# A change to a kernel

A Trainium2 kernel in raw Bass. Each change is traced through the code before it is run; then its result is given, and at the end why.

## The inputs

From the reference program:

~~~python
kernel_name = 'mk_gps_d1_gnn_r8_198a88'
~~~

The reference program's inputs, by name, type and shape:

~~~text
x: float32 [6250, 256]
src: int32 [206250]
dst: int32 [206250]
edge_attr_16: float32 [206250, 16]
L0_gnn_W1: float32 [256, 256]
L0_gnn_b1: float32 [256]
L0_gnn_W2: float32 [256, 256]
L0_gnn_b2: float32 [256]
L0_gnn_eps: float32 [1]
L0_mix_Wq: float32 [256, 256]
L0_mix_Wkv: float32 [512, 256]
L0_mix_Wproj: float32 [256, 256]
L0_mix_bproj: float32 [256]
L0_ffn_W_ih: float32 [1024, 256]
L0_ffn_W_hh: float32 [1024, 256]
L0_ffn_b_ih: float32 [1024]
L0_ffn_b_hh: float32 [1024]
L0_ffn_W_lin: float32 [2, 256]
L0_ffn_b_lin: float32 [2]
L0_ffn_fw_att: float32 [1, 256]
L0_ffn_bw_att: float32 [1, 256]
~~~

## The kernel

This version passes the check below. Parts that the changes do not touch are left out, as marked.

~~~python
from contextlib import ExitStack
import concourse.bass as bass
from concourse import mybir
F32 = mybir.dt.float32
BF16 = mybir.dt.bfloat16
I32 = mybir.dt.int32
ALU = mybir.AluOpType
ACT = mybir.ActivationFunctionType
AX = mybir.AxisListType.X
ds = bass.ds
P = 128
N, D = 6250, 256
E = 206250
TP = 125
NT = N // TP
BN = 250
NB = N // BN
EPS = 1e-5
XCH = 5
XT = NT // XCH
EB = 2048
EJ = EB // P
NS = -(-E // EB)
ETAIL = E - (NS - 1) * EB
WIN = 128
WSHIFT = 7
G4 = 4 * D
LS = 50
CH = N // LS
HC = 2 * CH
TOL2 = float(2.0 ** -16) ** 2
COUNT_FROM_ONE = ("m_mm", "pj_ps", "step_done", "pool_tick", "xt_A", "xt_agg", "pj_act", "h_v", "so_act", "k_v", "q_v",
                  "mix_st", "pass_mm", "pre_st0", "pre_st1", "pre_used0", "pre_used1")
BIG = 12800
def build(nc, a, out):
    x, src, dst = a["x"], a["src"], a["dst"]
    xn_d = nc.dram_tensor("xn_rows", (N + 1, D), F32).ap()
    mix_d = nc.dram_tensor("x_plus_mix", (NB, P, 2 * BN), F32).ap()
    pre_d = nc.dram_tensor("gates_of_x", (LS, P, 4 * HC), F32).ap()
    win_d = nc.dram_tensor("windows", (NS, 2), I32).ap()
    with ExitStack() as ctx:
        def sb(name, cols, dt=F32, parts=P):
            return ctx.enter_context(nc.sbuf_tensor(name, [parts, cols], dt))
        def sem(name):
            return ctx.enter_context(nc.semaphore(name))
        bufA, bufB, bufC = sb("bufA", BIG), sb("bufB", BIG), sb("bufC", BIG)
        x_rows = bufA[0:TP, 0:NT * D].rearrange("p (t d) -> p t d", d=D)
        xnT = bufA[:, 0:2 * N].rearrange("p (c n) -> p c n", c=2)
        ls_in = bufA[:, 0:LS * HC].rearrange("p (t c j) -> p t c j", c=2, j=CH)
        cum = bufA[:, 0:2 * (N + 1)].rearrange("p (c n) -> p c n", c=2)
        raw_ih = bufB[:, 0:8 * D].rearrange("p (m d) -> p m d", d=D)
        raw_hh = bufB[:, 8 * D:16 * D].rearrange("p (m d) -> p m d", d=D)
        raw_q = bufB[:, 16 * D:18 * D].rearrange("p (m d) -> p m d", d=D)
        raw_kv = bufB[:, 18 * D:22 * D].rearrange("p (m d) -> p m d", d=D)
        raw_p = bufB[:, 22 * D:24 * D].rearrange("p (m d) -> p m d", d=D)
        agg = bufB[:, :].rearrange("p (c n) -> p c n", c=2)
        hs = bufB[:, 0:(LS + 1) * HC].rearrange("p (t c j) -> p t c j", c=2, j=CH)
        pre_out = [bufB[:, 256 + v * 4 * HC:256 + (v + 1) * 4 * HC].rearrange("p (g n) -> p g n", g=4) for v in range(2)]
        pre_in = [bufA[:, v * 4 * HC:(v + 1) * 4 * HC].rearrange("p (g n) -> p g n", g=4) for v in range(2)]
        dst_i = bufC[0:NS, 0:EB].bitcast(I32)
        src_i = bufC[0:NS, EB:2 * EB].bitcast(I32)
        dst_f = bufC[0:NS, 2 * EB:3 * EB]
        src_f = bufC[0:NS, 3 * EB:4 * EB]
        gath = bufC[:, 0:2 * EJ * D].rearrange("p (u j d) -> p u j d", u=2, d=D)
        onehot = bufC[:, 2 * EJ * D:2 * EJ * D + EJ * WIN].rearrange("p (j w) -> p j w", w=WIN)
        x1T = bufC[:, 0:2 * N].rearrange("p (c n) -> p c n", c=2)
        wih, whh = sb("wih", 2 * G4), sb("whh", 2 * G4)
        wq, wk, wv, wp = (sb(n, 2 * D) for n in ("wq", "wk", "wv", "wp"))
        wihv, whhv = (w[:, :].rearrange("p (k o) -> p k o", k=2) for w in (wih, whh))
        wqv, wkv, wvv, wpv = (w[:, :].rearrange("p (k o) -> p k o", k=2) for w in (wq, wk, wv, wp))
        rel_buf = sb("rel_buf", EJ * NS)
        relT = rel_buf[:, :].rearrange("p (j s) -> p j s", j=EJ)
        w1v, w2v = (rel_buf[:, v * 2 * D:(v + 1) * 2 * D].rearrange("p (k o) -> p k o", k=2) for v in range(2))
        src_buf = sb("src_buf", EJ * NS, I32)
        srcT = src_buf[:, :].rearrange("p (j s) -> p j s", j=EJ)
        whb = [src_buf[:, c * G4 // 2:(c + 1) * G4 // 2].bitcast(BF16) for c in range(2)]
        idx = sb("idx", 2 * EJ, I32)[:, :].rearrange("p (u j) -> p u j", u=2)
        ident = sb("ident", P)
        iota_f, pass_off = sb("iota_f", WIN), sb("pass_off", N // WIN + 2)
        ones = sb("ones", P)
# ... lines 81 to 95 left out
        eps_ln = sb("eps_ln", 1)
        mn, mx = sb("mn", 1), sb("mx", 1)
        win_i = sb("win_i", 4, I32)
        win_row = sb("win_row", 2 * NS, I32, 1)
        tick = sb("tick", 32)
        ctxb = sb("ctxb", 2 * P)[:, :].rearrange("p (a n) -> p a n", a=2)
        ksb = sb("ksb", 2 * P)[:, :].rearrange("p (a n) -> p a n", a=2)
        worst, good, flag = sb("worst", 1), sb("good", 1), sb("flag", 1, I32)
        scr = sb("scr", 3072)
        bias_f = scr[0:8, 0:4 * P].rearrange("p (a n) -> p a n", a=4)
        iota_i = scr[:, 512:512 + WIN].bitcast(I32)
        pass_i = scr[:, 768:768 + N // WIN + 2].bitcast(I32)
        zrow = scr[0:1, 1024:1024 + D]
        xr_s = [scr[0:TP, u * 256:u * 256 + D] for u in range(2)]
# ... lines 110 to 119 left out
        rs = wp[:, 0:BN]
        tg_c = [scr[:, 512 * v:512 * v + 2 * HC].rearrange("p (a n) -> p a n", a=2) for v in (0, 1)]
        s_if = scr[:, 1024:1024 + 2 * HC].rearrange("p (a n) -> p a n", a=2)
        s_o, th = scr[:, 1536:1536 + HC], scr[:, 1536 + HC:1536 + 2 * HC]
        prod = scr[:, 2048:2048 + 2 * HC].rearrange("p (a n) -> p a n", a=2)
        init_c = scr[:, 2560:2560 + HC].rearrange("p (c j) -> p c j", c=2)
        h_low = scr[:, 2816:2816 + HC].bitcast(BF16).rearrange("p (u c j) -> p u c j", u=2, c=2)
        pre_kept = [[w[:, 0:2 * HC].rearrange("p (g n) -> p g n", g=2) for w in pair] for pair in ((wq, wk), (wv, wp))]
        dif = src_buf[:, G4:G4 + 4 * (CH - 1)].bitcast(F32).rearrange("p (a j) -> p a j", a=4)
        lg0, gsel = [scr[:, v * BN:(v + 1) * BN] for v in range(2)], scr[:, 512:512 + BN]
        suf, res = part[2:4], part[4:6]
        outs = [w[0:TP, :].rearrange("p (t d) -> p t d", d=D) for w in (wq, wk)]
        psum = ctx.enter_context(nc.psum_tensor("psum", [P, 8, 512], F32))
        def bank(b, c=2, w=BN, parts=P):
            return psum[0:parts, b, 0:c * w].rearrange("p (c n) -> p c n", c=c)
        S = {n: sem(n) for n in (
            "ld_edges", "ld_w", "ld_w12", "ld_small", "ld_bias", "src_filled", "ident_ok", "const_ok", "const_v",
            "edge_v", "rel_ok", "win_st", "win_ok", "tr_ps", "tr_sb", "ln_v", "ln_std", "ln_r", "std_act", "eps_v", "xn_ok", "xn_st", "filled",
            "bias_v", "bias_mv", "agg_zero",
            "idx_ok", "pool_tick", "gat0", "gat1", "oh_ok", "pass_mm", "agg_v", "step_done",
            "xr_ld0", "xr_ld1", "xt_ps", "xt_agg", "xt_slot", "xt_A", "k_ps", "k_neg", "k_act", "q_neg", "k_v", "m_mm",
            "ctx_sb", "ctx_z", "ctx_ps", "ctx_v",
            "q_ps", "q_act", "q_v", "nd_ps", "nd_v", "pj_ps", "pj_act", "mix_st", "x2_ld0", "x2_ld1",
            "y1_ps", "y1_act", "mx_ld0", "mx_ld1", "y2_ps", "x1_v", "mean_ps", "xc_v", "sq_act", "var_ps", "var_v", "xs_v",
            "st_v", "g_mm", "i_mm", "f_mm", "o_mm", "si_act", "sf_act", "so_act", "prod_v", "c_v", "th_act", "h_v",
            "sw_d", "sw_v", "cnt_mm", "flag_v", "w_low", "pre_mm", "kept_v", "pre_st0", "pre_st1", "pre_ld0", "pre_ld1", "pre_used0", "pre_used1",
            "pe_swept", "lin_v", "lg_mm", "lg_act", "lg_g", "lg_v", "cum_v", "suf_act", "t_v", "out_mm", "out_act", "out_st0", "out_st1")}
        ld_x = [sem(f"ld_x{q}") for q in range(XCH)]
        groups = []
        for g in range(EJ // 4):
            groups.append(([dst_f[:, (4 * g + j) * P:(4 * g + j + 1) * P] for j in range(4)], NS,
                           relT[:, 4 * g:4 * g + 4, :], "edge"))
        for g in range(EJ // 4):
            groups.append(([src_f[:, (4 * g + j) * P:(4 * g + j + 1) * P] for j in range(4)], NS,
                           srcT[:, 4 * g:4 * g + 4, :], "edge"))
        for raw, m0, w in ((raw_kv, 0, wkv), (raw_kv, 2, wvv), (raw_q, 0, wqv), (raw_p, 0, wpv)):
            groups.append(([raw[:, m0 + m, k * P:(k + 1) * P] for k in range(2) for m in range(2)], P,
                           w[:, :, :].rearrange("p k (m o) -> p (k m) o", m=2), "w"))
        for raw, w in ((raw_ih, wihv), (raw_hh, whhv)):
            for k in range(2):
                for mg in range(2):
                    groups.append(([raw[:, 4 * mg + m, k * P:(k + 1) * P] for m in range(4)], P,
                                   w[:, k, mg * 512:(mg + 1) * 512].rearrange("p (m o) -> p m o", m=4), "w"))
        def gnn_schedule(e, step):
            with e.Fori(0, NT // 2) as i:
                for u in range(2):
                    step(2 * i + u, u, "tile", 2 * i + u)
            step(None, None, "context", None)
            with e.Fori(0, (NB - 1) // 2) as i:
                for v in range(2):
                    step(NT + 4 * i + 2 * v, 0, "block", 2 * i + v, v)
                    step(NT + 4 * i + 2 * v + 1, 1, None, None)
            step(NT + 2 * NB - 2, 0, "block", NB - 1, 0)
            for s in range(NT + 2 * NB - 1, NS):
                step(s, s % 2, None, None)
        GATE_ORDER = (2, 0, 1, 3)
        def skewed(e, iteration, stages):
            first = stages + 1
            for i in range(first):
                iteration(i, i % 2)
            pairs = (NB - first) // 2
            with e.Fori(0, pairs) as r:
                for u in range(2):
                    iteration(first + 2 * r + u, (first + u) % 2, inner=True)
            for i in range(first + 2 * pairs, NB + stages - 1):
                iteration(i, i % 2)
        block = ctx.enter_context(nc.Block())
        @block.sync
        def _(sp):
            sp.dma_start(dst_i[0:NS - 1, :], dst[0:(NS - 1) * EB].rearrange("(s e) -> s e", e=EB)).then_inc(S["ld_edges"], 16)
            sp.dma_start(dst_i[NS - 1:NS, 0:ETAIL], dst[(NS - 1) * EB:E].rearrange("(s e) -> s e", s=1)).then_inc(S["ld_edges"], 16)
            sp.dma_start(dst_i[NS - 1:NS, ETAIL:EB], dst[E - (EB - ETAIL):E].rearrange("(s e) -> s e", s=1)).then_inc(S["ld_edges"], 16)
            sp.wait_ge(S["src_filled"], 1)
            sp.dma_start(src_i[0:NS - 1, :], src[0:(NS - 1) * EB].rearrange("(s e) -> s e", e=EB)).then_inc(S["ld_edges"], 16)
            sp.dma_start(src_i[NS - 1:NS, 0:ETAIL], src[(NS - 1) * EB:E].rearrange("(s e) -> s e", s=1)).then_inc(S["ld_edges"], 16)
            for q in range(XCH):
                sp.dma_start(x_rows[:, q * XT:(q + 1) * XT, :],
                             x[q * XT * TP:(q + 1) * XT * TP, :].rearrange("(t p) d -> p t d", p=TP)).then_inc(ld_x[q], 16)
            sp.wait_ge(S["edge_v"], 6)
            sp.dma_start(win_d, win_i[0:NS, 0:2]).then_inc(S["win_st"], 16)
            sp.wait_ge(S["filled"], 3)
            sp.dma_start(xn_d[N:N + 1, :], zrow[0:1, :]).then_inc(S["xn_st"], 16)
            sp.wait_ge(S["win_st"], 16)
            sp.dma_start(win_row[0:1, :], win_d.rearrange("(a s) c -> a (s c)", a=1)).then_inc(S["win_ok"], 16)
            for q in range(XCH):
                sp.wait_ge(S["xn_ok"], q + 1)
                sp.dma_start(xn_d[q * XT * TP:(q + 1) * XT * TP, :].rearrange("(t p) d -> p t d", p=TP),
                             x_rows[:, q * XT:(q + 1) * XT, :]).then_inc(S["xn_st"], 16)
            sp.wait_ge(S["bias_v"], 6)
            sp.wait_ge(S["const_ok"], 3)
            for k in range(3):
                sp.dma_start(bias24[8 * k:8 * k + 8, :], bias_b[:, k, :]).then_inc(S["bias_mv"], 16)
                if k:
                    sp.dma_start(sel24[8 * k:8 * k + 8, :], sel24[0:8, :]).then_inc(S["bias_mv"], 16)
            sp.wait_ge(S["xn_st"], 16 * (XCH + 1))
            def step(s, u, what, b, v=0):
                if what == "tile":
                    sp.wait_ge(S["m_mm"], 1 + b)
                    sp.dma_start(xr_s[u], xn_d[ds(b * TP, TP), :]).then_inc(S[f"xr_ld{u}"], 16)
                if what == "block":
                    sp.wait_ge(S["pj_ps"], 1 + b)
                    sp.dma_start(x2[v],
                                 x[ds(b * BN, BN), :].rearrange("(t p) d -> p t d", p=TP)).then_inc(S[f"x2_ld{v}"], 16)
                    sp.wait_ge(S["pj_act"], 1 + b + 1)
                    sp.dma_start(mix_d[ds(b, 1), :, :].rearrange("b p n -> p (b n)"),
                                 mixo[:, :]).then_inc(S["mix_st"], 16)
            gnn_schedule(sp, step)
            sp.wait_ge(S["step_done"], 1 + NS + 1)
            sp.dma_start(w1v, a["L0_gnn_W1"].rearrange("(k p) o -> p k o", p=P)).then_inc(S["ld_w12"], 16)
            sp.dma_start(w2v, a["L0_gnn_W2"].rearrange("(k p) o -> p k o", p=P)).then_inc(S["ld_w12"], 16)
            sp.wait_ge(S["mix_st"], 1 + 16 * NB)
            def tail(i, par, inner=False):
                if inner or i < NB:
                    if inner or i >= 2:
                        sp.wait_ge(S["x1_v"], 2 * (i - 1))
                    sp.dma_start(mixi[par], mix_d[ds(i, 1), :, :].rearrange("b p (c n) -> p (b c) n", c=2)).then_inc(S[f"mx_ld{par}"], 16)
# ... lines 236 to 246 left out
            def store(i, par):
                sp.wait_ge(S["out_act"], i + 1)
                sp.dma_start(out[ds(i * BN, BN), :].rearrange("(t p) d -> p t d", p=TP), outs[par]).then_inc(S[f"out_st{par}"], 16)
# ... lines 250 to 256 left out
        def _(pool):
            pool.wait_ge(S["filled"], 3)
            pool.affine_select(out=ident[:, :], in_=ident[:, :], compare_op=ALU.not_equal, fill=1.0, base=0,
                               pattern=[[-1, P]], channel_multiplier=1).then_inc(S["ident_ok"], 1)
# ... lines 261 to 265 left out
            pool.affine_select(out=sel24[0:8, :].rearrange("p (q j) -> p q j", q=8),
                               in_=sel24[0:8, :].rearrange("p (q j) -> p q j", q=8), compare_op=ALU.not_equal,
                               fill=1.0, base=0, pattern=[[-1, 8], [0, CH]], channel_multiplier=1).then_inc(S["const_ok"], 1)
            pool.dma_start(raw_kv, a["L0_mix_Wkv"].rearrange("(m p) d -> p m d", p=P)).then_inc(S["ld_w"], 16)
            pool.dma_start(raw_q, a["L0_mix_Wq"].rearrange("(m p) d -> p m d", p=P)).then_inc(S["ld_w"], 16)
            pool.dma_start(raw_p, a["L0_mix_Wproj"].rearrange("(m p) d -> p m d", p=P)).then_inc(S["ld_w"], 16)
            pool.dma_start(raw_ih, a["L0_ffn_W_ih"].rearrange("(m p) d -> p m d", p=P)).then_inc(S["ld_w"], 16)
            pool.dma_start(raw_hh, a["L0_ffn_W_hh"].rearrange("(m p) d -> p m d", p=P)).then_inc(S["ld_w"], 16)
            pool.dma_start(eps_c, a["L0_gnn_eps"].partition_broadcast(P)).then_inc(S["ld_small"], 16)
            pool.dma_start(blc, a["L0_ffn_b_lin"].partition_broadcast(P)).then_inc(S["ld_small"], 16)
            with nc.allow_non_contiguous_dma(reason="six vectors of 256 elements, onto the partitions"):
                for c, name in ((b1c, "L0_gnn_b1"), (b2c, "L0_gnn_b2"), (bpc, "L0_mix_bproj")):
                    pool.dma_start(c, a[name].rearrange("(m p) -> p m", p=P)).then_inc(S["ld_small"], 16)
                for c, name in ((fwc, "L0_ffn_fw_att"), (bwc, "L0_ffn_bw_att")):
                    pool.dma_start(c, a[name].rearrange("a (m p) -> p (a m)", p=P)).then_inc(S["ld_small"], 16)
                pool.dma_start(lin_c[:, :], a["L0_ffn_W_lin"].rearrange("l (k p) -> p (l k)", p=P)).then_inc(S["ld_small"], 16)
            for m in range(8):
                for k, name in enumerate(("L0_ffn_b_ih", "L0_ffn_b_hh")):
                    pool.dma_start(bias_f[m:m + 1, k, :], a[name][m * P:(m + 1) * P].rearrange("(a n) -> a n", a=1)).then_inc(S["ld_bias"], 16)
            pool.wait_ge(S["xn_st"], 16 * (XCH + 1))
            pool.wait_ge(S["tr_sb"], 2 * EJ // 4)
            def step(s, u, what, b, v=0):
                if what == "context":
                    return
                first = isinstance(s, int) and s < 2
                if not first:
                    pool.wait_ge(S["step_done"], 1 + s)
                pool.wait_ge(S["pool_tick"], 1 + s)
                pool.tensor_copy(idx[:, u, :], srcT[:, :, ds(s, 1)].rearrange("p j s -> p (j s)")).then_inc(S["idx_ok"], 1)
                pool.wait_ge(S["idx_ok"], s + 1)
                pool.tensor_tensor(tick[0:1, 0:1], ones[0:1, 0:1], ones[0:1, 0:1], ALU.add
                                   ).then_inc(S["pool_tick"], 1)
                for j in range(EJ):
                    pool.indirect_dma_start(out=gath[:, u, j, :], out_offset=None, in_=xn_d,
                                            in_offset=bass.IndirectOffsetOnAxis(ap=idx[:, u, j:j + 1], axis=0)
                                            ).then_inc(S[f"gat{u}"], 16)
            gnn_schedule(pool, step)
            pool.wait_ge(S["step_done"], 1 + NS + 1)
            for c in range(2):
                pool.tensor_copy(whb[c], whhv[:, c, :]).then_inc(S["w_low"], 1)
        @block.tensor
        def _(pe):
            mm = pe.matmul
            pe.wait_ge(S["ident_ok"], 1)
            for n, (blocks, rows, _, kind) in enumerate(groups):
                if kind == "edge":
                    pe.wait_ge(S["rel_ok"], 1 if n < EJ // 4 else 2)
                else:
                    pe.wait_ge(S["ld_w"], 80)
                if n >= 4:
                    pe.wait_ge(S["tr_sb"], n - 3)
                for j, b in enumerate(blocks):
                    last = pe.transpose(psum[:, 4 + n % 4, j * P:j * P + rows], b, ident[0:rows, 0:rows])
                last.then_inc(S["tr_ps"], 1)
            ng = len(groups)
            pe.wait_ge(S["tr_sb"], ng)
            pe.wait_ge(S["win_ok"], 16)
            pe.wait_ge(S["agg_zero"], 1)
            passes = pe.alloc_register("pe_passes")
            pe.reg_mov(passes, 0)
            def step(s, u, what, b, v=0):
                if what == "context":
                    pe.wait_ge(S["ctx_sb"], 2)
                    for h in range(2):
                        for k in range(2):
                            mm(psum[:, 2, h * P:(h + 1) * P], MT[:, k * D + h * P:k * D + (h + 1) * P],
# ... lines 332 to 341 left out
                if what == "block":
# ... lines 343 to 347 left out
                    last.then_inc(S["q_ps"], 1)
                pe.wait_ge(S[f"gat{u}"], 8 * EJ * (s - u) + 16 * EJ)
                n = pe.value_load(win_row[0:1, ds(s * 2 + 1, 1)], min_val=1, max_val=NT)
                p0 = pe.snap(passes)
                with pe.Fori(0, n) as k:
                    pe.wait_ge(S["oh_ok"], p0 + k + 1)
                    for h in range(2):
                        for j in range(EJ):
                            last = mm(psum[:, 0, h * WIN:(h + 1) * WIN], gath[:, u, j, h * P:(h + 1) * P],
                                      onehot[:, j, :], start=(j == 0), stop=(j == EJ - 1))
                    last.then_inc(S["pass_mm"], 1)
                pe.reg_add(passes, p0, n)
# ... lines 360 to 389 left out
            pe.wait_ge(S["ld_w12"], 32)
            pe.wait_ge(S["step_done"], 1 + NS + 1)
            pe.wait_ge(S["const_v"], 2)
            def tail(i, par, inner=False):
# ... lines 394 to 420 left out
                if ok(3):
                    b, q = i - 3, 1 - par
                    pe.wait_ge(S["sq_act"], b + 1)
                    if inner or b >= 2:
                        pe.wait_ge(S["std_act"], b - 1)
                    for k in range(2):
                        last = mm(psum[:, 6 + q, 0:BN], inv_d[:, :], sq[q][:, k, :], start=(k == 0), stop=(k == 1))
# ... lines 428 to 432 left out
            def gate_bank(u, m):
                return psum[:, 4 * u + m // 2, (m % 2) * CH:(m % 2 + 1) * CH]
            def project(t, u):
                for g in GATE_ORDER:
                    mm(psum[:, 4 * u + g, 0:HC], bias24[:, :], sel24[:, g * HC:(g + 1) * HC],
                       start=True, stop=False, skip_group_check=True)
                    for m in (2 * g, 2 * g + 1):
                        for c in range(2):
                            last = mm(gate_bank(u, m), wihv[:, c, m * P:(m + 1) * P],
                                      ls_in[:, ds(t, 1), c, :].rearrange("p t j -> p (t j)"),
                                      start=False, stop=False, skip_group_check=True)
                    last.then_inc(S["pre_mm"], 1)
            def put_back(gates, u):
                for g in GATE_ORDER:
                    last = mm(psum[:, 4 * u + g, 0:HC], ident[:, :], gates[g], start=True, stop=False, skip_group_check=True)
                return last
            def recur(weights, h, u, gates, done):
                for m in gates:
                    for c in range(2):
                        last = mm(gate_bank(u, m), weights[c][:, m * P:(m + 1) * P], h[c],
                                  start=False, stop=(c == 1), skip_group_check=True)
                last.then_inc(done, 1)
            def first_step(t, u):
                h = [h_low[:, u, c, :] for c in range(2)]
                pe.wait_ge(S["h_v"], 1 + t)
                pe.wait_ge(S["kept_v"], 4 * t + 1)
                recur(whb, h, u, (4, 5), S["g_mm"])
                pe.wait_ge(S["kept_v"], 4 * t + 2)
                recur(whb, h, u, (0, 1), S["i_mm"])
                pe.wait_ge(S["kept_v"], 4 * t + 3)
                recur(whb, h, u, (2, 3), S["f_mm"])
                pe.wait_ge(S["kept_v"], 4 * t + 4)
                recur(whb, h, u, (6, 7), S["o_mm"])
                pe.wait_ge(S["so_act"], 1 + t)
# ... lines 467 to 479 left out
            def time_step(done, t, u):
                h = [hs[:, ds(t, 1), c, :].rearrange("p t j -> p (t j)") for c in range(2)]
                weights = [whhv[:, c, :] for c in range(2)]
                pe.wait_ge(S["h_v"], 1 + done)
                recur(weights, h, u, (4, 5), S["g_mm"])
                recur(weights, h, u, (0, 1), S["i_mm"])
                recur(weights, h, u, (2, 3), S["f_mm"])
                recur(weights, h, u, (6, 7), S["o_mm"])
                pe.wait_ge(S["so_act"], 1 + done)
# ... lines 489 to 513 left out
            def logits(i, par, first):
                if not first:
                    pe.wait_ge(S["lg_g"], i - 1)
                for l in range(2):
                    for k in range(2):
                        last = mm(psum[:, 6 + par, l * BN:(l + 1) * BN], lin_rep[:, 2 * l + k, :],
                                  hs[:, ds(2 * i + 1, 2), k, :], start=(k == 0), stop=(k == 1))
                last.then_inc(S["lg_mm"], 1)
# ... lines 522 to 527 left out
            def rows(i, par, first):
                pe.wait_ge(S["t_v"], 4 * i + 4)
                if not first:
                    pe.wait_ge(S["out_act"], i - 1)
                for t in range(2):
                    for c in range(2):
                        last = pe.transpose(psum[0:TP, par, t * D + c * P:t * D + (c + 1) * P],
                                            res[par][:, c, t * TP:(t + 1) * TP], ident[:, :])
                last.then_inc(S["out_mm"], 1)
            rows(0, 0, True)
            rows(1, 1, True)
            with pe.Fori(1, (NB - 1) // 2) as r:
                for u in range(2):
                    rows(2 * r + u, u, False)
            rows(NB - 1, 0, False)
        @block.scalar
        def _(act):
            fn = act.activation
            act.wait_ge(S["eps_v"], 1)
            for n, (blocks, rows, to, kind) in enumerate(groups):
                if n >= 8 and n % 2 == 0 and (n - 8) // 2 < XCH:
                    q = (n - 8) // 2
                    act.wait_ge(S["ln_v"], 2 * (q + 1))
                    fn(rstd[q % 2][0:TP, :], mv[q % 2][0:TP, :].rearrange("p (t c) -> p t c", c=2)[:, :, 1], ACT.Sqrt,
                       bias=eps_ln[0:TP, :]).then_inc(S["ln_std"], 1)
                act.wait_ge(S["tr_ps"], n + 1)
                fn(to, psum[:, 4 + n % 4, :].rearrange("p (j n) -> p j n", j=4)[:, :, 0:rows], ACT.Copy).then_inc(S["tr_sb"], 1)
            act.wait_ge(S["ld_small"], 128)
            def elu_parts(e, r, z, negated, done, b):
                fn(e, z, ACT.Relu, scale=-1.0).then_inc(S[negated], 1)
                fn(r, z, ACT.Relu)
                act.wait_ge(S[negated], b + 1)
                fn(e, e, ACT.Exp, scale=-1.0).then_inc(S[done], 1)
            def step(s, u, what, b, v=0):
                if what == "tile":
                    act.wait_ge(S["xt_ps"], b + 1)
                    act.wait_ge(S["xt_agg"], 1 + b)
                    fn(xt_s[u], bank(2 + u, 2, TP), ACT.Copy).then_inc(S["xt_slot"], 1)
                    act.wait_ge(S["xt_slot"], b + 1)
                    fn(xnT[:, :, ds(b * TP, TP)], xt_s[u], ACT.Copy).then_inc(S["xt_A"], 1)
                    act.wait_ge(S["k_ps"], b + 1)
                    act.wait_ge(S["k_v"], 1 + b)
                    elu_parts(k_e, k_r, psum[0:TP, 4 + u, 0:D], "k_neg", "k_act", b)
                if what == "block":
                    act.wait_ge(S["q_ps"], b + 1)
                    act.wait_ge(S["q_v"], 1 + b)
                    elu_parts(part[0], part[1], bank(2), "q_neg", "q_act", b)
                    act.wait_ge(S["pj_ps"], 1 + b + 1)
                    act.wait_ge(S["mix_st"], 1 + b * 16)
                    for m in range(2):
                        last = fn(mixo[:, m * BN:(m + 1) * BN], bank(5)[:, m, :], ACT.Identity, bias=bpc[:, m:m + 1])
                    last.then_inc(S["pj_act"], 1)
            gnn_schedule(act, step)
            def tail(i, par, inner=False):
# ... lines 582 to 594 left out
                if ok(3):
                    b, q = i - 3, 1 - par
                    act.wait_ge(S["var_ps"], b + 1)
                    if inner or b >= 2:
                        act.wait_ge(S["var_v"], b - 1)
                    fn(sd[q], psum[:, 6 + q, 0:BN], ACT.Sqrt, bias=eps_ln[:, :]).then_inc(S["std_act"], 1)
            skewed(act, tail, 4)
            act.wait_ge(S["st_v"], 4)
            def time_step(now, u):
                act.wait_ge(S["g_mm"], now)
                fn(tg_c[u][:, 0, :], psum[:, 4 * u + 2, 0:HC], ACT.Tanh)
                act.wait_ge(S["i_mm"], now)
                fn(s_if[:, 0, :], psum[:, 4 * u, 0:HC], ACT.Sigmoid).then_inc(S["si_act"], 1)
                act.wait_ge(S["f_mm"], now)
                fn(s_if[:, 1, :], psum[:, 4 * u + 1, 0:HC], ACT.Sigmoid).then_inc(S["sf_act"], 1)
                act.wait_ge(S["o_mm"], now)
                fn(s_o[:, :], psum[:, 4 * u + 3, 0:HC], ACT.Sigmoid).then_inc(S["so_act"], 1)
                act.wait_ge(S["c_v"], now)
                fn(th[:, :], tg_c[1 - u][:, 1, :], ACT.Tanh).then_inc(S["th_act"], 1)
# ... lines 614 to 637 left out
            def logits(i, par, first):
                act.wait_ge(S["lg_mm"], i + 1)
                if not first:
                    act.wait_ge(S["lg_g"], i - 1)
                fn(lg0[par], psum[:, 6 + par, 0:BN], ACT.Identity, bias=blc[:, 0:1]).then_inc(S["lg_act"], 1)
# ... lines 643 to 649 left out
            def suffix(i, par):
                if not isinstance(i, int) or i >= 2:
                    act.wait_ge(S["t_v"], 4 * i - 4)
                for c in range(2):
                    last = fn(suf[par][:, c, :], cum[:, c, ds(i * BN + 1, BN)], ACT.Identity, bias=tbw[:, c:c + 1],
                              scale=nbw[:, c:c + 1])
                last.then_inc(S["suf_act"], 1)
            def rows_out(i, par):
                act.wait_ge(S["out_mm"], i + 1)
                if not isinstance(i, int) or i >= 2:
                    act.wait_ge(S[f"out_st{par}"], 8 * (i - par))
                fn(outs[par], psum[0:TP, par, :].rearrange("p (t d) -> p t d", t=2), ACT.Copy).then_inc(S["out_act"], 1)
# ... lines 662 to 665 left out
            with act.Fori(0, (NB - 3) // 2) as r:
                for u in range(2):
                    suffix(2 * r + u + 3, 1 - u)
                    rows_out(2 * r + u + 2, u)
            rows_out(NB - 1, (NB - 1) % 2)
        @block.vector
        def _(dve):
            tt, ts, stt = dve.tensor_tensor, dve.tensor_scalar, dve.scalar_tensor_tensor
            dve.memset(eps_ln[:, :], EPS).then_inc(S["eps_v"], 1)
            for c, n in enumerate(COUNT_FROM_ONE, 8):
                dve.memset(tick[0:1, c:c + 1], 0.0).then_inc(S[n], 1)
            dve.memset(src_i[96:NS, :], N).then_inc(S["src_filled"], 1)
            dve.memset(ident[:, :], 0.0).then_inc(S["filled"], 1)
            dve.memset(sel24[0:8, :], 0.0).then_inc(S["filled"], 1)
            dve.memset(ones[:, :], 1.0)
            dve.memset(zrow, 0.0).then_inc(S["filled"], 1)
            dve.wait_ge(S["ld_edges"], 80)
            dve.tensor_copy(dst_f, dst_i).then_inc(S["edge_v"], 1)
            dve.wait_ge(S["edge_v"], 1)
            dve.tensor_reduce(mn[0:NS, :], dst_f, AX, ALU.min)
            dve.tensor_reduce(mx[0:NS, :], dst_f, AX, ALU.max).then_inc(S["edge_v"], 1)
            dve.wait_ge(S["edge_v"], 2)
            dve.tensor_copy(win_i[0:NS, 0:1], mn[0:NS, :]).then_inc(S["edge_v"], 1)
            tt(win_i[0:NS, 2:3], mx[0:NS, :], mn[0:NS, :], ALU.subtract).then_inc(S["edge_v"], 1)
            dve.wait_ge(S["edge_v"], 4)
            ts(win_i[0:NS, 3:4], win_i[0:NS, 2:3], WSHIFT, None, ALU.arith_shift_right).then_inc(S["edge_v"], 1)
            ts(dst_f, dst_f, mn[0:NS, 0:1], None, ALU.subtract).then_inc(S["rel_ok"], 1)
            dve.wait_ge(S["edge_v"], 5)
            ts(win_i[0:NS, 1:2], win_i[0:NS, 3:4], 1.0, None, ALU.add).then_inc(S["edge_v"], 1)
            dve.tensor_copy(src_f, src_i).then_inc(S["rel_ok"], 1)
            def row_stats(q):
                dve.wait_ge(ld_x[q], 16)
                for t in range(XT):
                    last = dve.bn_stats(stats[0:TP, 6 * t:6 * t + 6], x_rows[:, q * XT + t, :])
                last.then_inc(S["ln_v"], 1)
                dve.wait_ge(S["ln_v"], 2 * q + 1)
                for t in range(XT):
                    last = dve.bn_aggr(mv[q % 2][0:TP, 2 * t:2 * t + 2], stats[0:TP, 6 * t:6 * t + 6])
                last.then_inc(S["ln_v"], 1)
                dve.wait_ge(S["ln_v"], 2 * q + 2)
            def row_norm(q):
                dve.wait_ge(S["ln_std"], q + 1)
                dve.reciprocal(rstd[q % 2][0:TP, :], rstd[q % 2][0:TP, :]).then_inc(S["ln_r"], 1)
                dve.wait_ge(S["ln_r"], q + 1)
                for t in range(XT):
                    last = ts(x_rows[:, q * XT + t, :], x_rows[:, q * XT + t, :], mv[q % 2][0:TP, 2 * t:2 * t + 1],
                              rstd[q % 2][0:TP, t:t + 1], ALU.subtract, ALU.mult)
                last.then_inc(S["xn_ok"], 1)
                dve.wait_ge(S["xn_ok"], q + 1)
            row_stats(0)
            for q in range(XCH):
                if q + 1 < XCH:
                    row_stats(q + 1)
                row_norm(q)
            dve.wait_ge(S["const_ok"], 3)
            dve.wait_ge(S["ld_small"], 128)
            dve.tensor_copy(iota_f[:, :], iota_i[:, :])
            dve.tensor_copy(pass_off[:, :], pass_i[:, :])
            dve.memset(inv_d[:, :], 1.0 / D)
            ts(eps1, eps_c, 1.0, None, ALU.add).then_inc(S["const_v"], 1)
            ts(nbw[:, :], bwc, -1.0, None, ALU.mult).then_inc(S["const_v"], 1)
            dve.wait_ge(S["const_v"], 2)
            dve.wait_ge(S["ld_bias"], 256)
            tt(bias_f[:, 2, :], bias_f[:, 0, :], bias_f[:, 1, :], ALU.add).then_inc(S["bias_v"], 1)
            dve.wait_ge(S["bias_v"], 1)
            dve.tensor_copy(bias_b[:, 0, :], bias_f[:, 2, :]).then_inc(S["bias_v"], 1)
            dve.wait_ge(S["bias_v"], 2)
            tt(bias_f[:, 3, :], bias_f[:, 2, :], bias_b[:, 0, :], ALU.subtract).then_inc(S["bias_v"], 1)
            dve.wait_ge(S["bias_v"], 3)
            dve.tensor_copy(bias_b[:, 1, :], bias_f[:, 3, :]).then_inc(S["bias_v"], 1)
            dve.wait_ge(S["bias_v"], 4)
            tt(bias_f[:, 2, :], bias_f[:, 3, :], bias_b[:, 1, :], ALU.subtract).then_inc(S["bias_v"], 1)
            dve.wait_ge(S["bias_v"], 5)
            dve.tensor_copy(bias_b[:, 2, :], bias_f[:, 2, :]).then_inc(S["bias_v"], 1)
            dve.wait_ge(S["tr_sb"], len(groups))
            dve.memset(psum[:, 6:8, :], 0.0)
            dve.memset(bufB[:, :], 0.0).then_inc(S["agg_zero"], 1)
            dve.wait_ge(S["agg_zero"], 1)
            dve.wait_ge(S["win_ok"], 16)
            passes = dve.alloc_register("dve_passes")
            dve.reg_mov(passes, 0)
            def step(s, u, what, b, v=0):
                if what == "context":
                    dve.wait_ge(S["m_mm"], 1 + NT)
                    dve.tensor_copy(MT[:, :], psum[:, 6, :]).then_inc(S["ctx_sb"], 1)
                    dve.tensor_copy(ksum[:, :], psum[:, 7, 0:D]).then_inc(S["ctx_sb"], 1)
                    dve.memset(ctxb[:, :, :], 0.0).then_inc(S["ctx_z"], 1)
                    dve.memset(ksb[:, :, :], 0.0).then_inc(S["ctx_z"], 1)
                    dve.wait_ge(S["ctx_z"], 2)
                    dve.wait_ge(S["ctx_ps"], 1)
                    for h in range(2):
                        for g in range(4):
                            q = slice(32 * g, 32 * g + 32)
                            dve.tensor_copy(ctxb[q, h, q], psum[q, 2, h * P + 32 * g:h * P + 32 * g + 32])
                            last = dve.tensor_copy(ksb[q, h, q], psum[q, 3, h * P + 32 * g:h * P + 32 * g + 32])
                    last.then_inc(S["ctx_v"], 1)
                    return
                base = dve.value_load(win_row[0:1, ds(s * 2, 1)], min_val=0, max_val=N - 1)
                n = dve.value_load(win_row[0:1, ds(s * 2 + 1, 1)], min_val=1, max_val=NT)
                p0 = dve.snap(passes)
                with dve.Fori(0, n) as k:
                    dve.wait_ge(S["pass_mm"], 1 + p0 + k)
                    stt(onehot, relT[:, :, ds(s, 1)].broadcast_to([P, EJ, WIN]), pass_off[:, ds(k, 1)],
                        iota_f[:, :].unsqueeze(1).broadcast_to([P, EJ, WIN]), ALU.subtract, ALU.is_equal).then_inc(S["oh_ok"], 1)
                    dve.wait_ge(S["pass_mm"], 1 + p0 + k + 1)
                    at = nc.s_assert_within(base + k * WIN, 0, N - 1,
                                            skip_runtime_bounds_check_because="it is at most the largest of dst")
                    w = agg[:, :, ds(at, WIN)]
                    tt(w, psum[:, 0, 0:2 * WIN].rearrange("p (c w) -> p c w", c=2), w, ALU.add).then_inc(S["agg_v"], 1)
                    dve.wait_ge(S["agg_v"], p0 + k + 1)
                dve.reg_add(passes, p0, n)
                dve.wait_ge(S["step_done"], 1 + s + 1)
                dve.memset(tick[0:1, 2:3], 0.0).then_inc(S["step_done"], 1)
                if what == "tile":
                    dve.wait_ge(S["xt_slot"], b + 1)
                    w = agg[:, :, ds(b * TP, TP)]
                    stt(w, xt_s[u], eps1, w, ALU.mult, ALU.add).then_inc(S["xt_agg"], 1)
                    dve.wait_ge(S["k_act"], b + 1)
                    tt(k_s[u], k_e, k_r, ALU.add).then_inc(S["k_v"], 1)
                    dve.wait_ge(S["xt_agg"], 1 + b + 2)
                if what == "block":
                    dve.wait_ge(S["q_act"], b + 1)
                    dve.wait_ge(S["mix_st"], 1 + b * 16)
                    tt(part[2], part[0], part[1], ALU.add).then_inc(S["q_v"], 1)
                    dve.wait_ge(S["nd_ps"], b + 1)
                    ts(rec, bank(4), 1e-6, None, ALU.max).then_inc(S["nd_v"], 1)
                    dve.wait_ge(S["nd_v"], 3 * b + 1)
                    dve.reciprocal(rec, rec).then_inc(S["nd_v"], 1)
                    dve.wait_ge(S["nd_v"], 3 * b + 2)
                    tt(part[3], bank(3), rec, ALU.mult).then_inc(S["nd_v"], 1)
            dve.memset(tick[0:1, 3:4], 0.0).then_inc(S["xt_agg"], 1)
            dve.memset(tick[0:1, 4:5], 0.0).then_inc(S["xt_A"], 1)
            dve.memset(tick[0:1, 5:6], 0.0).then_inc(S["step_done"], 1)
            gnn_schedule(dve, step)
            def tail(i, par, inner=False):
                ok = lambda s: inner or 0 <= i - s < NB
                if ok(1):
# ... lines 803 to 805 left out
                    for m in range(2):
                        stt(x1T[:, m, ds(b * BN, BN)], bank(2 + q)[:, m, :], b2c[:, m:m + 1], mixi[q][:, m, :],
                            ALU.add, ALU.add).then_inc(S["x1_v"], 1)
                if ok(2):
                    b, q = i - 2, par
                    dve.wait_ge(S["mean_ps"], b + 1)
                    if inner or b >= 2:
                        dve.wait_ge(S["xs_v"], b - 1)
                        dve.wait_ge(S["sq_act"], b - 1)
                    tt(xc[q], x1T[:, :, ds(b * BN, BN)], psum[:, 4 + q, 0:BN].unsqueeze(1).broadcast_to([P, 2, BN]),
                       ALU.subtract).then_inc(S["xc_v"], 1)
                if ok(3):
                    b, q = i - 3, 1 - par
                    dve.wait_ge(S["std_act"], b + 1)
                    dve.reciprocal(rs, sd[q]).then_inc(S["var_v"], 1)
                    dve.wait_ge(S["var_v"], b + 1)
                    for c in range(2):
                        last = tt(ls_in[:, 0:LS, c, ds(b * (BN // LS), BN // LS)].rearrange("p t j -> p j t"),
                                  xc[q][:, c, :].rearrange("p (j t) -> p j t", t=LS),
                                  rs.rearrange("p (j t) -> p j t", t=LS), ALU.mult)
# ... lines 826 to 837 left out
            def time_step(now, u, h, gate_o, tanh_c):
                dve.wait_ge(S["si_act"], now)
                tt(prod[:, 0, :], s_if[:, 0, :], tg_c[u][:, 0, :], ALU.mult)
                dve.wait_ge(S["sf_act"], now)
                tt(prod[:, 1, :], s_if[:, 1, :], tg_c[u][:, 1, :], ALU.mult).then_inc(S["prod_v"], 1)
                dve.wait_ge(S["prod_v"], now)
                tt(tg_c[1 - u][:, 1, :], prod[:, 0, :], prod[:, 1, :], ALU.add).then_inc(S["c_v"], 1)
                dve.wait_ge(S["th_act"], now)
                tt(h, gate_o, tanh_c, ALU.mult).then_inc(S["h_v"], 1)
            def keep(t, u, to):
                for j, g in enumerate(GATE_ORDER):
                    dve.wait_ge(S["pre_mm"], 4 * t + j + 1)
                    dve.tensor_copy(to[g], psum[:, 4 * u + g, 0:HC]).then_inc(S["kept_v"], 1)
            def first_step(t, u):
                time_step(t + 1, u, h_low[:, 1 - u, :, :].rearrange("p c j -> p (c j)"), s_o[:, :], th[:, :])
# ... lines 853 to 879 left out
            with dve.While(lambda: dve.snap(go) > dve.snap(k_r_)):
# ... lines 881 to 887 left out
                cN = tg_c[0][:, 1, :].rearrange("p (c j) -> p c j", c=2)
                tt(dif[:, 0:2, :], hs[:, LS, :, 0:CH - 1], hs[:, 0, :, 1:CH], ALU.subtract)
                tt(dif[:, 2:4, :], cN[:, :, 0:CH - 1], init_c[:, :, 1:CH], ALU.subtract).then_inc(S["sw_d"], 1)
                dve.wait_ge(S["sw_d"], kv * 6 + 1)
                tt(dif[:, :, :], dif[:, :, :], dif[:, :, :], ALU.mult).then_inc(S["sw_d"], 1)
                dve.tensor_copy(init_c[:, :, 1:CH], cN[:, :, 0:CH - 1]).then_inc(S["sw_d"], 1)
                dve.tensor_copy(hs[:, 0, :, 1:CH], hs[:, LS, :, 0:CH - 1]).then_inc(S["sw_d"], 1)
                dve.wait_ge(S["sw_d"], kv * 6 + 4)
                dve.tensor_reduce(worst[:, :], dif[:, :, :].rearrange("p a j -> p (a j)"), AX, ALU.max).then_inc(S["sw_d"], 1)
                dve.tensor_copy(cN, init_c[:, :, :]).then_inc(S["sw_d"], 1)
                dve.wait_ge(S["sw_d"], kv * 6 + 6)
                ts(good[:, :], worst[:, :], TOL2, None, ALU.is_le).then_inc(S["sw_v"], 1)
                dve.wait_ge(S["cnt_mm"], kv + 1)
                ts(flag[0:1, :], psum[0:1, 4, 0:1], P - 0.5, float(CH), ALU.is_lt, ALU.mult).then_inc(S["flag_v"], 1)
                dve.wait_ge(S["flag_v"], kv + 1)
                dve.reg_add(k_r_, kv, 1)
# ... lines 904 to 907 left out
            def gate(i, par, first):
                dve.wait_ge(S["lg_act"], i + 1)
                stt(gsel[:, :], psum[:, 6 + par, BN:2 * BN], blc[:, 1:2], lg0[par], ALU.add, ALU.is_gt).then_inc(S["lg_g"], 1)
                dve.wait_ge(S["lg_g"], i + 1)
                for c in range(2):
                    last = tt(cum[:, c, 1:N + 1].rearrange("p (j t) -> p t j", t=LS)[:, ds(2 * i, 2), :],
                              hs[:, ds(2 * i + 1, 2), c, :], gsel[:, :].rearrange("p (t j) -> p t j", t=2), ALU.mult)
                last.then_inc(S["lg_v"], 1)
                dve.wait_ge(S["lg_v"], i + 1)
# ... lines 917 to 920 left out
            for c in range(2):
                dve.tensor_tensor_scan(cum[:, c, 1:N + 1], ones[:, 0:1].broadcast_to([P, N]), cum[:, c, 1:N + 1], 0.0,
                                       ALU.mult, ALU.add).then_inc(S["cum_v"], 1)
            dve.wait_ge(S["cum_v"], 3)
            for c in range(2):
                ts(tbw[:, c:c + 1], cum[:, c, N:N + 1], bwc[:, c:c + 1], None, ALU.mult).then_inc(S["cum_v"], 1)
            def results(i, par, first):
                if not first:
                    dve.wait_ge(S["out_mm"], i - 1)
                for c in range(2):
                    last = stt(res[par][:, c, :].rearrange("p (j t) -> p j t", t=LS),
                               hs[:, 1:LS + 1, c, ds(i * (BN // LS), BN // LS)].rearrange("p t j -> p j t"), 2.0,
                               x1T[:, c, ds(i * BN, BN)].rearrange("p (j t) -> p j t", t=LS), ALU.mult, ALU.add)
                last.then_inc(S["t_v"], 1)
                dve.wait_ge(S["t_v"], 4 * i + 1)
                for c in range(2):
                    stt(res[par][:, c, :], cum[:, c, ds(i * BN, BN)], fwc[:, c:c + 1], res[par][:, c, :],
                        ALU.mult, ALU.add).then_inc(S["t_v"], 1)
                dve.wait_ge(S["t_v"], 4 * i + 3)
                dve.wait_ge(S["suf_act"], i + 1)
                tt(res[par], res[par], suf[par], ALU.add).then_inc(S["t_v"], 1)
            results(0, 0, True)
            results(1, 1, True)
# ... lines 944 to 947 left out
_INS = ["x", "src", "dst", "L0_gnn_W1", "L0_gnn_b1", "L0_gnn_W2", "L0_gnn_b2", "L0_gnn_eps",
        "L0_mix_Wq", "L0_mix_Wkv", "L0_mix_Wproj", "L0_mix_bproj", "L0_ffn_W_ih", "L0_ffn_W_hh", "L0_ffn_b_ih",
        "L0_ffn_b_hh", "L0_ffn_W_lin", "L0_ffn_b_lin", "L0_ffn_fw_att", "L0_ffn_bw_att"]
def kernel(**inputs):
# ... lines 952 to 957 left out
    for name in _INS:
        v = _np.ascontiguousarray(inputs[name])
        arrays[f"in_{name}_dram"] = v
        aps[name] = nc.dram_tensor(f"in_{name}_dram", v.shape, _mybir.dt.from_np(v.dtype), kind="ExternalInput").ap()
    out = nc.dram_tensor("out_0_dram", (N, D), _mybir.dt.float32, kind="ExternalOutput").ap()
# ... lines 963 to 966 left out
~~~

## The check

Each version is built for the chip and then run in the instruction-level simulator with its race detector on. The run must end, and the outputs must be finite and agree with the reference within bounds. A version can fail by a data race, a semaphore race, a deadlock, NaN or inf, wrong values, a read of memory that it has not written, or a refusal by the build. The simulator fills memory that was never written with NaN and refuses most reads of bytes that still belong to an earlier tile.

## Change 1, to the kernel above

~~~diff
--- before.py
+++ after.py
@@ -57,10 +57,10 @@
         hs = bufB[:, 0:(LS + 1) * HC].rearrange("p (t c j) -> p t c j", c=2, j=CH)
         pre_out = [bufB[:, 256 + v * 4 * HC:256 + (v + 1) * 4 * HC].rearrange("p (g n) -> p g n", g=4) for v in range(2)]
         pre_in = [bufA[:, v * 4 * HC:(v + 1) * 4 * HC].rearrange("p (g n) -> p g n", g=4) for v in range(2)]
-        dst_i = bufC[0:NS, 0:EB].bitcast(I32)
-        src_i = bufC[0:NS, EB:2 * EB].bitcast(I32)
-        dst_f = bufC[0:NS, 2 * EB:3 * EB]
-        src_f = bufC[0:NS, 3 * EB:4 * EB]
+        dst_i = bufC[0:NS, 4 * EB:5 * EB].bitcast(I32)
+        src_i = bufC[0:NS, 0:EB].bitcast(I32)
+        dst_f = bufC[0:NS, 5 * EB:6 * EB]
+        src_f = bufC[0:NS, EB:2 * EB]
         gath = bufC[:, 0:2 * EJ * D].rearrange("p (u j d) -> p u j d", u=2, d=D)
         onehot = bufC[:, 2 * EJ * D:2 * EJ * D + EJ * WIN].rearrange("p (j w) -> p j w", w=WIN)
         x1T = bufC[:, 0:2 * N].rearrange("p (c n) -> p c n", c=2)
@@ -134,7 +134,7 @@
             return psum[0:parts, b, 0:c * w].rearrange("p (c n) -> p c n", c=c)
         S = {n: sem(n) for n in (
             "ld_edges", "ld_w", "ld_w12", "ld_small", "ld_bias", "src_filled", "ident_ok", "const_ok", "const_v",
-            "edge_v", "rel_ok", "win_st", "win_ok", "tr_ps", "tr_sb", "ln_v", "ln_std", "ln_r", "std_act", "eps_v", "xn_ok", "xn_st", "filled",
+            "edge_v", "rel_ok", "src_ok", "win_st", "win_ok", "tr_ps", "tr_sb", "ln_v", "ln_std", "ln_r", "std_act", "eps_v", "xn_ok", "xn_st", "filled",
             "bias_v", "bias_mv", "agg_zero",
             "idx_ok", "pool_tick", "gat0", "gat1", "oh_ok", "pass_mm", "agg_v", "step_done",
             "xr_ld0", "xr_ld1", "xt_ps", "xt_agg", "xt_slot", "xt_A", "k_ps", "k_neg", "k_act", "q_neg", "k_v", "m_mm",
@@ -147,11 +147,8 @@
         ld_x = [sem(f"ld_x{q}") for q in range(XCH)]
         groups = []
         for g in range(EJ // 4):
-            groups.append(([dst_f[:, (4 * g + j) * P:(4 * g + j + 1) * P] for j in range(4)], NS,
-                           relT[:, 4 * g:4 * g + 4, :], "edge"))
-        for g in range(EJ // 4):
             groups.append(([src_f[:, (4 * g + j) * P:(4 * g + j + 1) * P] for j in range(4)], NS,
-                           srcT[:, 4 * g:4 * g + 4, :], "edge"))
+                           srcT[:, 4 * g:4 * g + 4, :], "src"))
         for raw, m0, w in ((raw_kv, 0, wkv), (raw_kv, 2, wvv), (raw_q, 0, wqv), (raw_p, 0, wpv)):
             groups.append(([raw[:, m0 + m, k * P:(k + 1) * P] for k in range(2) for m in range(2)], P,
                            w[:, :, :].rearrange("p k (m o) -> p (k m) o", m=2), "w"))
@@ -160,6 +157,9 @@
                 for mg in range(2):
                     groups.append(([raw[:, 4 * mg + m, k * P:(k + 1) * P] for m in range(4)], P,
                                    w[:, k, mg * 512:(mg + 1) * 512].rearrange("p (m o) -> p m o", m=4), "w"))
+        for g in range(EJ // 4):
+            groups.append(([dst_f[:, (4 * g + j) * P:(4 * g + j + 1) * P] for j in range(4)], NS,
+                           relT[:, 4 * g:4 * g + 4, :], "dst"))
         def gnn_schedule(e, step):
             with e.Fori(0, NT // 2) as i:
                 for u in range(2):
@@ -195,16 +195,16 @@
             for q in range(XCH):
                 sp.dma_start(x_rows[:, q * XT:(q + 1) * XT, :],
                              x[q * XT * TP:(q + 1) * XT * TP, :].rearrange("(t p) d -> p t d", p=TP)).then_inc(ld_x[q], 16)
-            sp.wait_ge(S["edge_v"], 6)
-            sp.dma_start(win_d, win_i[0:NS, 0:2]).then_inc(S["win_st"], 16)
             sp.wait_ge(S["filled"], 3)
             sp.dma_start(xn_d[N:N + 1, :], zrow[0:1, :]).then_inc(S["xn_st"], 16)
-            sp.wait_ge(S["win_st"], 16)
-            sp.dma_start(win_row[0:1, :], win_d.rearrange("(a s) c -> a (s c)", a=1)).then_inc(S["win_ok"], 16)
             for q in range(XCH):
                 sp.wait_ge(S["xn_ok"], q + 1)
                 sp.dma_start(xn_d[q * XT * TP:(q + 1) * XT * TP, :].rearrange("(t p) d -> p t d", p=TP),
                              x_rows[:, q * XT:(q + 1) * XT, :]).then_inc(S["xn_st"], 16)
+            sp.wait_ge(S["edge_v"], 6)
+            sp.dma_start(win_d, win_i[0:NS, 0:2]).then_inc(S["win_st"], 16)
+            sp.wait_ge(S["win_st"], 16)
+            sp.dma_start(win_row[0:1, :], win_d.rearrange("(a s) c -> a (s c)", a=1)).then_inc(S["win_ok"], 16)
             sp.wait_ge(S["bias_v"], 6)
             sp.wait_ge(S["const_ok"], 3)
             for k in range(3):
@@ -283,7 +283,7 @@
                 for k, name in enumerate(("L0_ffn_b_ih", "L0_ffn_b_hh")):
                     pool.dma_start(bias_f[m:m + 1, k, :], a[name][m * P:(m + 1) * P].rearrange("(a n) -> a n", a=1)).then_inc(S["ld_bias"], 16)
             pool.wait_ge(S["xn_st"], 16 * (XCH + 1))
-            pool.wait_ge(S["tr_sb"], 2 * EJ // 4)
+            pool.wait_ge(S["tr_sb"], EJ // 4)
             def step(s, u, what, b, v=0):
                 if what == "context":
                     return
@@ -308,10 +308,10 @@
             mm = pe.matmul
             pe.wait_ge(S["ident_ok"], 1)
             for n, (blocks, rows, _, kind) in enumerate(groups):
-                if kind == "edge":
-                    pe.wait_ge(S["rel_ok"], 1 if n < EJ // 4 else 2)
+                if kind == "w":
+                    pe.wait_ge(S["ld_w"], 80)
                 else:
-                    pe.wait_ge(S["ld_w"], 80)
+                    pe.wait_ge(S["src_ok" if kind == "src" else "rel_ok"], 1)
                 if n >= 4:
                     pe.wait_ge(S["tr_sb"], n - 3)
                 for j, b in enumerate(blocks):
@@ -545,8 +545,8 @@
             fn = act.activation
             act.wait_ge(S["eps_v"], 1)
             for n, (blocks, rows, to, kind) in enumerate(groups):
-                if n >= 8 and n % 2 == 0 and (n - 8) // 2 < XCH:
-                    q = (n - 8) // 2
+                if n >= 4 and n % 2 == 0 and (n - 4) // 2 < XCH:
+                    q = (n - 4) // 2
                     act.wait_ge(S["ln_v"], 2 * (q + 1))
                     fn(rstd[q % 2][0:TP, :], mv[q % 2][0:TP, :].rearrange("p (t c) -> p t c", c=2)[:, :, 1], ACT.Sqrt,
                        bias=eps_ln[0:TP, :]).then_inc(S["ln_std"], 1)
@@ -680,19 +680,7 @@
             dve.memset(ones[:, :], 1.0)
             dve.memset(zrow, 0.0).then_inc(S["filled"], 1)
             dve.wait_ge(S["ld_edges"], 80)
-            dve.tensor_copy(dst_f, dst_i).then_inc(S["edge_v"], 1)
-            dve.wait_ge(S["edge_v"], 1)
-            dve.tensor_reduce(mn[0:NS, :], dst_f, AX, ALU.min)
-            dve.tensor_reduce(mx[0:NS, :], dst_f, AX, ALU.max).then_inc(S["edge_v"], 1)
-            dve.wait_ge(S["edge_v"], 2)
-            dve.tensor_copy(win_i[0:NS, 0:1], mn[0:NS, :]).then_inc(S["edge_v"], 1)
-            tt(win_i[0:NS, 2:3], mx[0:NS, :], mn[0:NS, :], ALU.subtract).then_inc(S["edge_v"], 1)
-            dve.wait_ge(S["edge_v"], 4)
-            ts(win_i[0:NS, 3:4], win_i[0:NS, 2:3], WSHIFT, None, ALU.arith_shift_right).then_inc(S["edge_v"], 1)
-            ts(dst_f, dst_f, mn[0:NS, 0:1], None, ALU.subtract).then_inc(S["rel_ok"], 1)
-            dve.wait_ge(S["edge_v"], 5)
-            ts(win_i[0:NS, 1:2], win_i[0:NS, 3:4], 1.0, None, ALU.add).then_inc(S["edge_v"], 1)
-            dve.tensor_copy(src_f, src_i).then_inc(S["rel_ok"], 1)
+            dve.tensor_copy(src_f, src_i).then_inc(S["src_ok"], 1)
             def row_stats(q):
                 dve.wait_ge(ld_x[q], 16)
                 for t in range(XT):
@@ -717,6 +705,18 @@
                 if q + 1 < XCH:
                     row_stats(q + 1)
                 row_norm(q)
+            dve.tensor_copy(dst_f, dst_i).then_inc(S["edge_v"], 1)
+            dve.wait_ge(S["edge_v"], 1)
+            dve.tensor_reduce(mn[0:NS, :], dst_f, AX, ALU.min)
+            dve.tensor_reduce(mx[0:NS, :], dst_f, AX, ALU.max).then_inc(S["edge_v"], 1)
+            dve.wait_ge(S["edge_v"], 2)
+            dve.tensor_copy(win_i[0:NS, 0:1], mn[0:NS, :]).then_inc(S["edge_v"], 1)
+            tt(win_i[0:NS, 2:3], mx[0:NS, :], mn[0:NS, :], ALU.subtract).then_inc(S["edge_v"], 1)
+            dve.wait_ge(S["edge_v"], 4)
+            ts(win_i[0:NS, 3:4], win_i[0:NS, 2:3], WSHIFT, None, ALU.arith_shift_right).then_inc(S["edge_v"], 1)
+            ts(dst_f, dst_f, mn[0:NS, 0:1], None, ALU.subtract).then_inc(S["rel_ok"], 1)
+            dve.wait_ge(S["edge_v"], 5)
+            ts(win_i[0:NS, 1:2], win_i[0:NS, 3:4], 1.0, None, ALU.add).then_inc(S["edge_v"], 1)
             dve.wait_ge(S["const_ok"], 3)
             dve.wait_ge(S["ld_small"], 128)
             dve.tensor_copy(iota_f[:, :], iota_i[:, :])
~~~

### Trace

1. The diff, hunk by hunk.
- Views in bufC: dst_i, src_i, dst_f and src_f get new columns.
- Semaphore table: "src_ok" is added.
- groups: src blocks come first with kind "src"; weights follow; dst blocks come last with kind "dst".
- sync: the win_d store and win_row load move behind the five xn_d stores.
- Pool: the wait before the gathers drops from `2 * EJ // 4` to `EJ // 4` on tr_sb.
- PE: "w" waits on ld_w, "src" on src_ok, "dst" on rel_ok at 1.
- ACT: the five Sqrt slots move from n = 8..16 to n = 4..12.
- DVE: the src_f copy comes first; the dst chain moves behind the row_norm loop.

2. Layout of bufC in fp32 columns, with EB = 2048, EJ = 16, D = 256, WIN = 128. src_i is 0..2048, src_f 2048..4096, dst_i 8192..10240, dst_f 10240..12288. gath is 0..8192 (slot 0: 0..4096; slot 1: 4096..8192), and onehot is 8192..10240. BIG is 12800, so nothing leaves the tensor. New overlaps are gath slot 0 with src_i and src_f, and onehot with dst_i. dst_f now meets only x1T among the printed views. All four views still take rows 0..101 (NS = 101), so partitions are unchanged.

3. Who fills the moved views? Three DMAs fill dst_i: rows 0..99, then row 100 in two pieces. `dve.memset(src_i[96:NS, :], N)` fills src_i rows 96..100 and raises src_filled; sync waits on it before the two src loads. The remaining tail of row 100 keeps N, the zero row. Five DMAs of 16 make ld_edges 80, and DVE waits for 80 before the src_f copy. The later dst_f copy is on the same DVE queue behind that wait. Every byte is written before its first read.

4. Can the first gather overwrite src data still in use? Pool waits `S["tr_sb"], EJ // 4`, which is 4. ACT increments tr_sb once per group in order, so 4 means groups 0..3, exactly the four src groups. Each ACT copy waits `tr_ps >= n + 1`, raised by that group's last transpose; the Trainium skill's TensorE page says matmuls start and complete in program order, so all reads of src_f have ended. The read of src_i ended with src_ok, which PE awaited before group 0. The chain DVE, PE, ACT, Pool covers both. The same count completes srcT, whose 16 planes come from 4 groups of 4, so idx reads full data. Slot 1 touches no edge view at all.

5. Do gathers now run while later groups are still transposed? They may: Pool needs only xn_st 96 and tr_sb 4, while groups 12..19 may be in flight. Groups 4..15 read bufB, and 16..19 read dst_f at 10240 and up. The gathers end at 8192. Pool's `ones[0:1, 0:1]` is written by DVE ahead of the zrow memset that carries the third "filled" increment, and Pool waited for filled 3. For s = 0 Pool needs step_done 1 and pool_tick 1, both from the COUNT_FROM_ONE memsets. For s = 1 it needs step_done 2, which DVE raises just before gnn_schedule. For s = 2 it needs 3, raised after step 0's passes, so slot 0 is not refilled under PE's reads.

6. Does the onehot write hit dst_i too early? dst_i is read only by `dve.tensor_copy(dst_f, dst_i).then_inc(S["edge_v"], 1)`, followed by `dve.wait_ge(S["edge_v"], 1)`. The first stt into onehot is far behind it on DVE, so that wait closes the overlap. Its DMA writers were covered by ld_edges 80.

7. Group numbering: src 0..3, the small weights 4..7, ih/hh 8..15, dst 16..19; 20 as before. Banks are 4 + n % 4. Group 16 uses bank 4 after tr_sb 13, meaning group 12 is evacuated; group 4 awaits tr_sb 1; group 19 awaits 16. The DVE memset of banks 6 and 7 waits tr_sb 20, so no bank pair is left unordered.

8. Is there a cycle through the Sqrt slots? ACT finishes n = 0..3 with only src_ok behind it, which needs no layer norm. At n = 4 it awaits ln_v 2 from row_stats(0). DVE then does row_stats(1) and row_norm(0), which awaits ln_std 1. At n = 6 ACT awaits ln_v 4, already reached or reachable; at n = 8, ln_v 6 from row_stats(2), which follows row_norm(0). At n = 12 it awaits 10 from row_stats(4), behind row_norm(2), which needs ln_std 3 from n = 8. The fifth Sqrt precedes n = 16. Only then does PE need rel_ok, which follows row_norm(4) and ln_std 5. For groups 4..15 PE waits on ld_w and tr_sb alone, so the order has no ring.

9. Reuse of rstd and mv two q apart: Sqrt(2) at n = 8 awaits ln_v 6, which DVE raises after row_norm(0) and its xn_ok wait. row_stats(2) overwrites mv[0] after row_norm(0), which awaited Sqrt(0). Both buffers stay safe.

10. The moved DVE block: tensor_copy raises edge_v to 1, the max reduce to 2, the two win_i ops to 4, the shift to 5, the plus one to 6. Waits at 1, 2, 4 and 5 went with it. The in-place subtract follows the reduces' wait at 2, and win_i column 3 is read after the wait at 5. The src copy that shared rel_ok has its own semaphore, so rel_ok 1 can mean only the finished subtract. All operands are SBUF and the ops are unchanged.

11. Sync order: xn_ok 1..5 need DVE row norms, which need ld_edges, ld_x, and ACT and PE items, none of which wait on win_ok. Then edge_v 6, the win_d store, win_st 16 and the win_row load. PE and DVE await win_ok 16 before value_load; DVE raises bias_v independently of sync. The store of x_rows is safe from ACT's xnT writes, since the first xr load awaits xn_st 96 and ACT's write follows the PE work on it.

12. Scratch: zrow is at scr 1024, and xr_s at 0..512 over bias_f is loaded after sync's bias_v 6. iota_i and pass_i are copied by DVE ahead of agg_zero, which PE awaits before the steps. Lines 110 to 119 and parts of tail are left out; the diff alters no view there.

13. Forecast: no fault was found. The riskiest new access is the slot 0 gather over src_i and src_f, begun while other groups still run; `pool.wait_ge(S["tr_sb"], EJ // 4)` closes it because src groups are now 0..3. The expected outcome is a pass.

Verdict before the run: it passes the check (chance of passing: 94 in 100).

### Result

The version passed the check.

## Why change 1 passed

A near version failed with a data race:

~~~text
RaceCondition: Single-core race (core 0)
WRITE(bufC) without proper synchronization with prior op READ(bufC) which is DVE instruction #180, but this WRITE is only synchronized with DVE instructions through #179. The current op is SDMA packets on SWDGE queue 0 (qPoolDynamic) engines 0,1,2,3,4,5,6,7,8,9,10,11,12,13,14,15 (#29 on engine 0).
Prior Instruction I-3169 : DVE TensorCopy wait:S[xn_ok]>=5 out=[dt.float32@bufC_set+4096:[[12800, 101], [1, 2048]]] in=[dt.int32@bufC_set:[[12800, 101], [1, 2048]]]  update:S[edge_v]++1
[cut]
~~~

From that version to this one:

~~~diff
--- before.py
+++ after.py
@@ -58,8 +58,8 @@
         pre_out = [bufB[:, 256 + v * 4 * HC:256 + (v + 1) * 4 * HC].rearrange("p (g n) -> p g n", g=4) for v in range(2)]
         pre_in = [bufA[:, v * 4 * HC:(v + 1) * 4 * HC].rearrange("p (g n) -> p g n", g=4) for v in range(2)]
-        dst_i = bufC[0:NS, 0:EB].bitcast(I32)
-        src_i = bufC[0:NS, EB:2 * EB].bitcast(I32)
-        dst_f = bufC[0:NS, 2 * EB:3 * EB]
-        src_f = bufC[0:NS, 3 * EB:4 * EB]
+        dst_i = bufC[0:NS, 4 * EB:5 * EB].bitcast(I32)
+        src_i = bufC[0:NS, 0:EB].bitcast(I32)
+        dst_f = bufC[0:NS, 5 * EB:6 * EB]
+        src_f = bufC[0:NS, EB:2 * EB]
         gath = bufC[:, 0:2 * EJ * D].rearrange("p (u j d) -> p u j d", u=2, d=D)
         onehot = bufC[:, 2 * EJ * D:2 * EJ * D + EJ * WIN].rearrange("p (j w) -> p j w", w=WIN)
~~~

The change moves `dve.tensor_copy(dst_f, dst_i)` behind the row norms, while Pool's first gathers need only xn_st 96 and tr_sb 4 (the four src groups). xn_st 96 implies xn_ok 5, but nothing in those waits covers the later copy.

The near version kept dst_i at columns 0..2048 of bufC, inside gath slot 0 (0..4096). Its message names exactly this pair: the DVE TensorCopy from column 0 to column 4096, itself waiting on xn_ok 5, and a SWDGE write ordered only through DVE #179, one instruction earlier.

Here `dst_i = bufC[0:NS, 4 * EB:5 * EB].bitcast(I32)` starts at 8192, where gath ends. Besides x1T, a view used only from the later tail on, it overlaps only onehot there, written later by DVE itself behind `dve.wait_ge(S["edge_v"], 1)`. The src views that now fill slot 0 are finished when tr_sb reaches 4. In the kernel before the change, dst groups came first and Pool's tr_sb 8 covered them.

The rule, from the message and the code: a DMA write needs a wait chain from every earlier read of its bytes by another engine. Slot 1 over the old dst_f was held by step_done 2, which follows tr_sb 20; no run isolates that.

On a chip. No chip run of this version is shown, and a pass in the simulator leaves that open.

The trace in hindsight. Step 2's column table decided it: gath ends at 8192 and dst_i starts there; steps 4 and 6 order the remaining overlaps. No step names the late dst_i read against the gathers as the danger, and step 13 ranks src first.

Step 2: "New overlaps are gath slot 0 with src_i and src_f" is false for src_i, which already lay at 2048..4096, inside slot 0; src_f moved there from 6144..8192. Step 8: "with only src_ok behind it" is false: PE also waits ident_ok 1 and ACT waits eps_v 1; neither makes a cycle. Step 11: "DVE raises bias_v independently of sync" is too strong: DVE first waits for ld_edges 80 and every ld_x, which sync's DMAs raise; sync issues those before its own waits on xn_ok and bias_v, so there is still no cycle.

The pass settles, for the simulator, the cycle doubt of step 8 and the early gathers of step 5. Step 12's scratch claim partly rests on left-out lines.

To carry over. When a change delays a read of a staging buffer and loosens the wait before DMA writes into shared columns, compare column ranges and check that the remaining waits reach past that delayed read, not just the instruction before it.
